# A change to a kernel

A Trainium2 kernel in raw Bass. Each change is traced through the code before it is run; then its result is given, and at the end why.

## The inputs

From the reference program:

~~~python
kernel_name = 'mk_conv_preact_d4_conv_nchw16_0a193b'
~~~

The reference program's inputs, by name, type and shape:

~~~text
x: float32 [8, 16, 128, 128]
L0_conv_w_attn: float32 [144, 48]
L0_conv_w_attn_proj: float32 [48, 48]
L0_conv_w_fc: float32 [192, 48]
L0_conv_w_fc_proj: float32 [48, 192]
L0_conv_conv_w: float32 [16, 48]
L0_conv_conv_b: float32 [16]
L1_conv_Wc: float32 [16, 16]
L1_conv_bc: float32 [16]
L1_conv_W1: float32 [16, 16]
L1_conv_b1: float32 [16]
L1_conv_W2: float32 [16, 16]
L1_conv_b2: float32 [16]
L1_conv_W3: float32 [16, 16]
L1_conv_b3: float32 [16]
L1_conv_W4: float32 [16, 16]
L1_conv_b4: float32 [16]
L2_conv_A: float32 [16, 16, 9, 6]
L2_conv_Bc: float32 [16, 16, 9, 4]
L3_conv_base_weight: float32 [16, 16, 9, 9]
L3_conv_spline_weight: float32 [16, 16, 9, 9, 8]
L3_conv_spline_scaler: float32 [16, 16, 9, 9]
L3_conv_bias_weight: float32 [16]
~~~

## The kernel

This version passes the check below. Parts that the changes do not touch are left out, as marked.

~~~python
import concourse.bass as bass
from concourse import mybir
from contextlib import ExitStack
F32 = mybir.dt.float32
BF16 = mybir.dt.bfloat16
I32 = mybir.dt.int32
ALU = mybir.AluOpType
ACT = mybir.ActivationFunctionType
AX = mybir.AxisListType
P = 128
NB, C, H, W = 8, 16, 128, 128
HW = H * W
GN_EPS = 1e-5
PW = W + 1
SUB = 509
IMG = 33 * SUB
LINE = NB * IMG
NSUB = 4
# ... lines 19 to 28 stand in the diff
CG = 4
NCG = C // CG
KROWS = len(X_PARTS) * CG * DEG + 3
assert KROWS <= P
def image_rows(t):
    return t[:, PW:PW + H * PW].rearrange("p (h w) -> p h w", w=PW)[:, :, 1:1 + W]
class Chain:
    def __init__(self, engine, sem):
        self.engine, self.sem, self.n = engine, sem, 0
    def __call__(self, instruction):
        self.n += 1
        instruction.then_inc(self.sem, 1)
        self.engine.wait_ge(self.sem, self.n)
class Norm:
    CHUNKS = 32
    def __init__(self, nc, ctx, tag):
        def sb(name, shape):
            return ctx.enter_context(nc.sbuf_tensor(f"{tag}_{name}", shape, F32))
# ... lines 47 to 57 left out
        self.sums = ctx.enter_context(nc.psum_tensor(f"{tag}_sums", [P, 2], F32))
        self.pair_in = ctx.enter_context(nc.semaphore(f"{tag}_pair_in"))
        self.own_ready = ctx.enter_context(nc.semaphore(f"{tag}_own_ready"))
        self.mean_ready = ctx.enter_context(nc.semaphore(f"{tag}_mean_ready"))
        self.spread_ready = ctx.enter_context(nc.semaphore(f"{tag}_spread_ready"))
        self.var_ready = ctx.enter_context(nc.semaphore(f"{tag}_var_ready"))
        self.std_ready = ctx.enter_context(nc.semaphore(f"{tag}_std_ready"))
    def sync_part(self, sp, pair_dram):
        sp.dma_start(self.pair[:], pair_dram).then_inc(self.pair_in, 16)
    def vector_part(self, dve, link, x, chunk_in):
# ... lines 68 to 70 left out
        for k in range(self.CHUNKS):
            chunk_in(dve, k)
            last = v.bn_stats(self.stats[:, k, :], x(k, n))
# ... lines 74 to 81 left out
        v.tensor_tensor(self.spread[:], self.own[:, 1:2], self.dev[:, 1:2],
                        ALU.add).then_inc(self.spread_ready, 1)
# ... lines 84 to 86 left out
    def tensor_part(self, pe):
# ... lines 88 to 90 left out
        t.matmul(self.sums[:, 0:1], self.pair[:], self.own[:, 0:1], start=True, stop=True).then_inc(self.mean_ready, 1)
        pe.wait_ge(self.spread_ready, 1)
        t.matmul(self.sums[:, 1:2], self.pair[:], self.spread[:], start=True, stop=True).then_inc(self.var_ready, 1)
    def scalar_part(self, act):
        act.wait_ge(self.var_ready, 1)
        self.nc.scalar.activation(self.std[:], self.sums[:, 1:2], ACT.Sqrt, bias=self.eps[:]).then_inc(self.std_ready, 1)
EMB = 3 * C
SETS = 2
F2 = SETS * EMB
HEADS, HEAD = 4, 12
SH = SETS * HEADS
CW = 8
TW = CW + 2
# ... lines 104 to 110 left out
T_WIDTHS = (3, 3, 2, 2)
C_GROUPS = {"conv": (2, "out"), "mlp": (6, "mlp"), "proj": (6, "attn")}
class Plan:
# ... lines 114 to 119 left out
        self.last = pair * NCHUNK + t - 2
        self.t_base, self.t_at = self.ring(T_GROUPS)
        self.c_base, self.c_at = self.ring(C_GROUPS)
    def ring(self, groups):
# ... lines 124 to 132 left out
        at, n = {"first": 0}, sizes[-1] if self.first else 0
        for name, (size, of) in groups.items():
# ... lines 135 to 150 left out
def norm0(nc, x, pair, g0):
    ROWS = 32
    with ExitStack() as ctx:
        def sb(name, shape, dt=F32):
            return ctx.enter_context(nc.sbuf_tensor(name, shape, dt))
        def sem(name):
            return ctx.enter_context(nc.semaphore(name))
        norm = Norm(nc, ctx, "n0")
        X = sb("n0_x", [P, HW])
        G = sb("n0_g", [P, H, W + 2])
        x_in = [sem(f"n0_x_in{k}") for k in range(8)]
        chain, ready, stored = sem("n0_chain"), sem("n0_ready"), sem("n0_stored")
# ... lines 163 to 189 left out
def layer0(nc, io, g0, x1):
    with ExitStack() as ctx:
        def sb(name, shape, dt=F32):
            return ctx.enter_context(nc.sbuf_tensor(name, shape, dt))
        def ps(name, shape):
            return ctx.enter_context(nc.psum_tensor(name, shape, F32))
        def sem(name):
            return ctx.enter_context(nc.semaphore(name))
# ... lines 198 to 206 left out
        TB = sb("a_tb", [P, F2, W + 2])
# ... lines 208 to 219 left out
        G = sb("a_g", [P, 2, 3, 512])
# ... lines 221 to 226 left out
        qps = ps("a_qps", [P, 2, 512])
# ... lines 228 to 230 left out
        tb_in, xb_in, xb_ready, stored = sem("a_tb_in"), sem("a_xb_in"), sem("a_xb_ready"), sem("a_stored")
# ... lines 232 to 239 left out
        q_made, q_read = sem("a_q_made"), sem("a_q_read")
        f_made, f_read = sem("a_f_made"), sem("a_f_read")
        c_made, c_read = sem("a_c_made"), sem("a_c_read")
# ... lines 243 to 649 left out
def layer1(nc, x1, x2, pw, pair, w1):
    TILE = 1024
    NT = HW // TILE
    LOADS = 8
    with ExitStack() as ctx:
        def sb(name, shape, dt=F32):
            return ctx.enter_context(nc.sbuf_tensor(name, shape, dt))
        def sem(name):
            return ctx.enter_context(nc.semaphore(name))
        X = sb("l1_x", [P, HW])
        with ExitStack() as ctx1:
            def sb1(name, shape, dt=F32):
                return ctx1.enter_context(nc.sbuf_tensor(name, shape, dt))
            norm = Norm(nc, ctx1, "n1")
            G = sb1("l1_g", [P, HW])
# ... lines 665 to 673 left out
            fps = ctx1.enter_context(nc.psum_tensor("l1_fps", [P, 2, 132], F32))
            gps = ctx1.enter_context(nc.psum_tensor("l1_gps", [P, 2, 2, 512], F32))
# ... lines 676 to 692 left out
            with nc.Block() as block:
# ... lines 694 to 742 left out
                def _(pe):
# ... lines 744 to 746 left out
                    for m in range(2):
                        t.matmul(fps[:, m, 0:P], mats[:, m, :], scaled[:, m, :], start=True, stop=True)
                        last = t.matmul(fps[:, m, P:P + 1], scaled[:, m, :], vecs[:, m:m + 1], start=True, stop=True)
                    last.then_inc(fold_made, 1)
                    pe.wait_ge(g_ready, 1)
                    with pe.Fori(0, NT // 2) as it:
                        for j in range(2):
                            at = it * (2 * TILE) + j * TILE
                            for m in range(2):
                                pe.wait_ge(tanh_done, it * 4 + j * 2 + m + 2)
                                for q in range(2):
                                    last = t.matmul(gps[:, m, q, :], fold[:, m, :], G[:, bass.ds(at + q * 512, 512)],
# ... lines 759 to 761 left out
                            for q in range(2):
                                last = t.matmul(ops[:, q, :], mats[:, 4, :], mix[:, j, q * 512:(q + 1) * 512],
# ... lines 764 to 781 left out
def powers(nc, ctx, X, pw, pair):
    CH = SUB
    NCH = IMG // CH
    BUF = 3
    STORES = 3 * DEG
    with ExitStack() as ctx2:
        def sb(name, shape, dt=F32):
            return ctx2.enter_context(nc.sbuf_tensor(name, shape, dt))
        def sem(name):
            return ctx2.enter_context(nc.semaphore(name))
        norm = Norm(nc, ctx2, "n2")
        GP = sb("pw_g", [P, IMG])
        up = sb("pw_up", [P, DEG - 1, CH])
        hi = sb("pw_hi", [P, BUF, DEG, CH], BF16)
        mid = sb("pw_mid", [P, BUF, DEG, CH], BF16)
        lo = sb("pw_lo", [P, BUF, DEG, CH], BF16)
# ... lines 798 to 806 left out
        stored = [sem(f"pw_stored{u}") for u in range(BUF)]
        with nc.Block() as block:
            @block.sync
            def _(sp):
                for u in range(BUF):
                    sp.sem_inc(stored[u], 16)
                norm.sync_part(sp, pair)
                lines = pw.rearrange("t c i (b n) -> t i b c n", b=NB)
                with sp.Fori(0, NCH // BUF) as it:
                    for u in range(BUF):
                        k = it * BUF + u
                        for part, (t, ready) in enumerate(((hi, hi_ready), (mid, mid_ready), (lo, lo_ready))):
                            sp.wait_ge(ready, k * DEG + DEG)
                            for i in range(DEG):
                                sp.dma_start(lines[part, i, :, :, bass.ds(k * CH, CH)], t[:, u, i, :]).then_inc(stored[u], 16)
                for u in range(BUF):
                    sp.wait_ge(stored[u], NCH // BUF * STORES * 16 + 16)
# ... lines 824 to 827 left out
            def _(dve):
# ... lines 829 to 832 left out
                v.tensor_scalar(image_rows(GP), X[:].rearrange("p (h w) -> p h w", w=W), norm.rstd[:], norm.shift[:],
                                ALU.mult, ALU.add).then_inc(padded, 1)
                dve.wait_ge(padded, 1)
                with dve.Fori(0, NCH // BUF) as it:
                  for u in range(BUF):
# ... lines 838 to 840 left out
                    for i, (a, b) in enumerate(((0, 0), (1, 0), (1, 1), (3, 0))):
                        v.tensor_tensor(up[:, i, :], of[a], of[b], ALU.mult).then_inc(up_ready, 1)
                        dve.wait_ge(up_ready, k * (DEG - 1) + i + 1)
                    for i in range(DEG):
                        dve.wait_ge(hi_ready, k * DEG + i + 1)
                        v.tensor_tensor(rest[:, i, :], of[i], hi[:, u, i, :], ALU.subtract).then_inc(rest_ready, 1)
                    dve.wait_ge(stored[u], it * (STORES * 16) + 16)
                    for i in range(DEG):
                        dve.wait_ge(mid_ready, k * DEG + i + 1)
                        v.tensor_tensor(lo[:, u, i, :], rest[:, i, :], mid[:, u, i, :], ALU.subtract).then_inc(lo_ready, 1)
# ... lines 851 to 855 left out
            def _(act):
# ... lines 857 to 859 left out
                with act.Fori(0, NCH // BUF) as it:
                  for u in range(BUF):
                    k = it * BUF + u
                    act.wait_ge(stored[u], it * (STORES * 16) + 16)
                    for i in range(DEG):
                        if i:
                            act.wait_ge(up_ready, k * (DEG - 1) + i)
                        src = up[:, i - 1, :] if i else GP[:, bass.ds(k * CH, CH)]
                        s.activation(hi[:, u, i, :], src, ACT.Copy).then_inc(hi_ready, 1)
                    for i in range(DEG):
                        act.wait_ge(rest_ready, k * DEG + i + 1)
                        s.activation(mid[:, u, i, :], rest[:, i, :], ACT.Copy).then_inc(mid_ready, 1)
# ... lines 872 to 900 stand in the diff
            return ctx.enter_context(nc.sbuf_tensor(name, shape, dt))
        def sem(name):
            return ctx.enter_context(nc.semaphore(name))
        wst = sb("l2_wst", [KROWS, 2, wcols], BF16)
        with ExitStack() as ctx0:
            raw = ctx0.enter_context(nc.sbuf_tensor("l2_raw", [KROWS, 2, wcols], F32))
            part = ctx0.enter_context(nc.sbuf_tensor("l2_part", [KROWS, wcols], BF16))
            total = ctx0.enter_context(nc.sbuf_tensor("l2_total", [KROWS, wcols], F32))
            mask = ctx0.enter_context(nc.sbuf_tensor("l2_mask", [KROWS, 3], F32))
            w_in = sem("l2_w_in")
            wchain = sem("l2_wchain")
            with nc.Block() as block:
                @block.sync
                def _(sp):
                    for k in range(2):
                        sp.dma_start(raw[:, k, :], l2w[k]).then_inc(w_in, 16)
                    sp.dma_start(mask[:], l2w[2]).then_inc(w_in, 16)
                @block.vector
                def _(dve):
                    v = nc.vector
                    link = Chain(dve, wchain)
                    dve.wait_ge(w_in, 48)
                    for k in range(2):
                        link(v.tensor_copy(part[:], raw[:, k, :]))
                        link(v.tensor_scalar(total[:], part[:], mask[:, 0:1], None, ALU.mult))
                        for m in (1, 2):
                            link(v.tensor_tensor(raw[:, k, :], raw[:, k, :], part[:], ALU.subtract))
                            link(v.tensor_copy(part[:], raw[:, k, :]))
# ... lines 929 to 968 stand in the diff
                sp.dma_start(sums[:], l2w[3]).then_inc(c_in, 16)
# ... lines 970 to 976 stand in the diff
                    for x_part, times in ((0, 3), (1, 2), (2, 1)):
                        for r in range(times):
                            for cg in range(NCG):
                                src = pw[x_part, cg * CG:(cg + 1) * CG, :, bass.ds(g * SUP, SUP)].rearrange("c i n -> (c i) n")
                                sp.dma_start(mv[rows:rows + CG * DEG, u, cg, :], src).then_inc(mv_in[u], 16)
# ... lines 982 to 1024 stand in the diff
                        return t.matmul(out, wst[:, k, n * P:(n + 1) * P], x[:, n // NPP, cols], start=True, stop=True)
                    for cg in (2 * (n - NPAIRED), 2 * (n - NPAIRED) + 1):
                        at = NPAIRED * P + cg * P
# ... lines 1028 to 1150 stand in the diff
CROWS = 4
CHN = CROWS * QW
NCK = (H + 2 + CROWS - 1) // CROWS
NOUT = H // CROWS
PARITY, QUAD = 2, NB // 2
UNIT = QUAD * CHN
GX, BSLOTS = 3, 3
assert QUAD * 32 == P and NCK == NOUT + 1
def layer3(nc, x2, out2, pair, l3w, g3, out):
    with ExitStack() as ctx:
        def sb(name, shape, dt=F32):
            return ctx.enter_context(nc.sbuf_tensor(name, shape, dt))
        def sem(name):
            return ctx.enter_context(nc.semaphore(name))
        X = sb("l3_x", [P, HW])
        wsp = sb("l3_wsp", [P, PARITY, 9, 32])
        wba = sb("l3_wba", [P, 9, NB, C])
# ... lines 1168 to 1170 left out
        with ExitStack() as ctx1:
            def sb1(name, shape, dt=F32):
                return ctx1.enter_context(nc.sbuf_tensor(name, shape, dt))
            PIECES = 8
            ROWS = H // PIECES
            norm = Norm(nc, ctx1, "n3")
            Y = sb1("l3_y", [P, 3, ROWS * PW])
            G = sb1("l3_g", [P, NCK * CROWS, QW])
            sw = sb1("l3_sw", [P, 9, 9, C])
            scaler = sb1("l3_scaler", [P, 9, 9, C])
            bw = sb1("l3_bw", [P, 9, 9, C])
            x_in = [sem(f"l3_x_in{k}") for k in range(PIECES)]
            w_in = sem("l3_w_in")
            added, chain = sem("l3_added"), sem("l3_chain")
            zeroed, g_ready, g_stored = sem("l3_zeroed"), sem("l3_g_ready"), sem("l3_g_stored")
            with nc.Block() as block:
                @block.sync
                def _(sp):
                    for k in range(PIECES):
                        n = HW // PIECES
# ... lines 1191 to 1198 stand in the diff
                            for t, src in ((sw, l3w[0]), (scaler, l3w[1]), (bw, l3w[2]), (place, l3w[3]), (cbias, l3w[4]),
                                           (mask, l3w[5])):
                                sp.dma_start(t[:], src).then_inc(w_in, 16)
                    for k in range(PIECES):
                        sp.wait_ge(g_ready, k + 1)
                        lo = k * ROWS // CROWS
                        hi = lo + ROWS // CROWS if k < PIECES - 1 else NCK
                        for j in range(QUAD):
                            to = g3[lo:hi, :, :, j, :].rearrange("k e c n -> (e c) k n")
                            src = G[32 * j:32 * j + 32, lo * CROWS:hi * CROWS, :].rearrange("p (k r) w -> p k (r w)", r=CROWS)
                            sp.dma_start(to, src).then_inc(g_stored, 16)
                    sp.wait_ge(g_stored, PIECES * QUAD * 16)
                @block.gpsimd
                def _(pool):
# ... lines 1213 to 1215 left out
                    g.memset(G[:, H + 1:, :], 0.0).then_inc(zeroed, 1)
                    g.memset(G[:, 1:H + 1, 0:1], 0.0).then_inc(zeroed, 1)
                    g.memset(G[:, 1:H + 1, W + 1:], 0.0).then_inc(zeroed, 1)
                @block.vector
                def _(dve):
                    v = nc.vector
                    link = Chain(dve, chain)
                    def piece_in(e, k):
# ... lines 1224 to 1230 left out
                        v.tensor_tensor(xk, xk, yk, ALU.add).then_inc(added, 1)
                        e.wait_ge(added, p + 1)
                        if p == 3:
# ... lines 1234 to 1240 left out
                            for b in range(NB):
                                last = v.tensor_scalar(wba[:, :, b, :], sw[:, 0, :, :], mask[:, b:b + 1], None, ALU.mult)
# ... lines 1243 to 1246 left out
                    for k in range(PIECES):
                        v.tensor_scalar(G[:, 1 + k * ROWS:1 + (k + 1) * ROWS, 1:1 + W], x3[:, k * ROWS:(k + 1) * ROWS, :],
                                        norm.rstd[:], norm.shift[:], ALU.mult, ALU.add).then_inc(g_ready, 1)
# ... lines 1250 to 1257 left out
        S = sb("l3_s", [P, BSLOTS, CHN])
# ... lines 1259 to 1262 left out
        ops = ctx.enter_context(nc.psum_tensor("l3_ops", [P, 2, 512], F32))
# ... lines 1264 to 1269 left out
        o_made, o_done, stored = sem("l3_o_made"), sem("l3_o_done"), sem("l3_o_stored")
        NUNIT = NCK * PARITY
        outv = out.rearrange("b c h w -> (b c) (h w)")
        with nc.Block() as block:
            @block.sync
            def _(sp):
                def store(k):
                    sp.wait_ge(o_done, k + 1)
                    sp.dma_start(outv[:, k * 512:(k + 1) * 512], X[:, k * 512:(k + 1) * 512]).then_inc(stored, 16)
                for n in range(NUNIT):
# ... lines 1280 to 1282 left out
                    src = g3[k, e].rearrange("c j n -> c (j n)").unsqueeze(0).broadcast_to([SPLINE, C, UNIT])
# ... lines 1284 to 1294 left out
            def _(act):
                s_ = nc.scalar
# ... lines 1297 to 1319 left out
            def _(dve):
# ... lines 1321 to 1329 left out
                def finish(k):
                    x = X[:, k * 512:(k + 1) * 512]
                    dve.wait_ge(o_made, k + 1)
                    v.scalar_tensor_tensor(x, ops[:, k % 2, :], cbias[:], x, ALU.add, ALU.add).then_inc(o_done, 1)
                slopes(0)
                for n in range(NUNIT):
# ... lines 1336 to 1339 left out
                    v.tensor_tensor(a2[:, n % 2, :], a2[:, n % 2, :], na[:, n % 2, :], ALU.mult).then_inc(a3_done, 1)
                    dve.wait_ge(b2_done, n + 1)
                    dve.wait_ge(nb_done, n + 1)
                    v.tensor_tensor(b2[:, n % 2, :], b2[:, n % 2, :], gx[:, n % GX, :], ALU.mult).then_inc(b3_done, 1)
# ... lines 1344 to 1348 left out
            def _(pool):
                g_ = nc.gpsimd
                for n in range(NUNIT):
# ... lines 1352 to 1354 left out
                    if e == 0 and k >= BSLOTS:
                        pool.wait_ge(o_made, k - BSLOTS + 1)
                    at = k % BSLOTS * CHN
# ... lines 1358 to 1360 left out
            def _(pe):
# ... lines 1362 to 1370 left out
                for k in range(NOUT):
                    bank = ops[:, k % 2, :]
# ... lines 1373 to 1378 left out
                    for dy in range(3):
                        for to, n, row in pieces(k, dy):
                            for dx in range(3):
                                t.matmul(rows_out[:, to:to + n, :], wba[:, 3 * dy + dx, :, :].rearrange("p b f -> p (b f)"),
                                         silu[:, row:row + n, dx:dx + W], start=first, stop=False, skip_group_check=True)
                                first = False
                    for e in range(PARITY):
                        pe.wait_ge(bases, PARITY * (k + 1) + e + 1)
                        base = B[:, e].rearrange("p j (r w) -> p j r w", w=QW)
                        for dy in range(3):
                            for to, n, row in pieces(k, dy):
                                for dx in range(3):
                                    for j in range(QUAD):
                                        last = t.matmul(rows_out[32 * j:32 * j + 32, to:to + n, :], wsp[:, e, 3 * dy + dx, :],
                                                        base[:, j, row:row + n, dx:dx + W], start=False,
                                                        stop=e == 1 and dy == 2 and dx == 2, skip_group_check=True)
                    last.then_inc(o_made, 1)
def build(nc, io, stages=(0, 1, 2, 3)):
    nc.disable_value_cache = True
    def dram(name, shape, dt=F32):
        return nc.dram_tensor(name, shape, dt, kind="Internal").ap()
# ... lines 1400 to 1406 stand in the diff
        g0 = dram("g0", (P, H, W + 2))
        norm0(nc, x, io["pair"], g0)
        layer0(nc, io, g0, x1)
# ... lines 1410 to 1416 stand in the diff
               g3, io["out"])
def lay_out(inputs):
    import numpy as np
    def diagonal(m, times):
        rows, cols = m.shape
        full = np.zeros((times * rows, times * cols), m.dtype)
        for k in range(times):
            full[k * rows:(k + 1) * rows, k * cols:(k + 1) * cols] = m
        return full
    a = {k: np.ascontiguousarray(v) for k, v in inputs.items()}
    f32 = np.float32
    got = {"x": a["x"]}
    got["pair"] = diagonal(np.full((2, 2), 0.5, f32), P // 2)
    wa = a["L0_conv_w_attn"]
    order = np.array([c * 3 + i for i in range(3) for c in range(C)])
    qkv = np.zeros((2, 48, 3, 2, 48), f32)
# ... lines 1433 to 1450 left out
    for name, src in (("w2_p", a["L2_conv_A"]), ("w2_q", a["L2_conv_Bc"])):
# ... lines 1452 to 1457 left out
        for cg in range(NCG):
            for c in range(CG):
                w = full[:, cg * CG + c]
                for j in range(len(X_PARTS)):
                    rows = slice(j * CG * DEG + c * DEG, j * CG * DEG + (c + 1) * DEG)
                    for k, p in enumerate(AROUND):
                        paired[rows, cg, k // 2, c, k % 2, :] = w[:, p, 1:].T
                    centre[rows, cg, (cg % 2) * CG + c, :] = w[:, CENTER, 1:].T
                for k, p in enumerate(AROUND):
                    paired[-3:, cg, k // 2, c, k % 2, :] = w[:, p, 0]
                centre[-3:, cg, (cg % 2) * CG + c, :] = w[:, CENTER, 0]
        got[name] = np.ascontiguousarray(np.concatenate([paired.reshape(KROWS, -1), centre.reshape(KROWS, -1)], axis=1))
    mask = np.zeros((KROWS, 3), f32)
    for j, part in enumerate(A_PARTS):
        mask[j * CG * DEG:(j + 1) * CG * DEG, part] = 1
    mask[-3:] = np.eye(3)
    got["w2_mask"] = mask
    sums = np.zeros((P, 2, 32), f32)
# ... lines 1476 to 1483 stand in the diff
    sc = a["L3_conv_spline_scaler"].transpose(1, 2, 3, 0)
    got["w3_scaler"] = np.ascontiguousarray(np.broadcast_to(sc, (SPLINE,) + sc.shape).reshape(P, 9, 9, C))
    bw = a["L3_conv_base_weight"].transpose(1, 2, 3, 0)
    got["w3_base"] = np.ascontiguousarray(np.broadcast_to(bw, (NB,) + bw.shape).reshape(P, 9, 9, C))
    got["w3_mask"] = np.repeat(np.eye(NB, dtype=f32), C, axis=0)
    got["w3_place"] = np.repeat(3.5 - np.arange(SPLINE), C).astype(f32).reshape(P, 1)
    got["w3_bias"] = np.tile(a["L3_conv_bias_weight"], NB).reshape(P, 1)
    return got
def kernel(**inputs):
    import numpy as np
    import concourse.bacc as bacc
# ... lines 1495 to 1497 left out
    io = {k: nc.dram_tensor(f"in_{k}", v.shape, mybir.dt.from_np(v.dtype), kind="ExternalInput").ap() for k, v in arrays.items()}
    io["out"] = nc.dram_tensor("out_x", (NB, C, H, W), F32, kind="ExternalOutput").ap()
    build(nc, io)
    r = run_bass_kernel_spmd(nc, [{f"in_{k}": v for k, v in arrays.items()}], core_ids=[0])
    return r.results[0]["out_x"]
~~~

## The check

Each version is built for the chip and then run in the instruction-level simulator with its race detector on. The run must end, and the outputs must be finite and agree with the reference within bounds. A version can fail by a data race, a semaphore race, a deadlock, NaN or inf, wrong values, a read of memory that it has not written, or a refusal by the build. The simulator fills memory that was never written with NaN and refuses most reads of bytes that still belong to an earlier tile.

## Change 1, to the kernel above

~~~diff
--- before.py
+++ after.py
@@ -19,10 +19,12 @@
 SUP = NSUB * SUB
 NSUP = LINE // SUP
 SLOTS = 3
-assert IMG >= (H + 2) * PW + 1 and NSUP * SUP == LINE and NSUP % SLOTS == 0
+assert IMG >= (H + 2) * PW + 1 and NSUP * SUP == LINE and NSUP % SLOTS == 0 and NSUP % 2 == 0
 OFFS = [dy * PW + dx for dy in (-1, 0, 1) for dx in (-1, 0, 1)]
 CENTER = 4
 AROUND = [n for n in range(9) if n != CENTER]
+MARGIN = 256
+assert MARGIN >= max(OFFS)
 X_PARTS = [0, 0, 0, 1, 1, 2]
 A_PARTS = [0, 1, 2, 0, 1, 0]
 DEG = 5
@@ -872,29 +874,33 @@
 NPP = len(AROUND) // 2
 NPAIRED = NCG * NPP
 NBLK = NPAIRED + 2
+NPAIR2 = NBLK // 2
+CPAIR = NPAIR2 - 1
 BODY = 6
 SUBS = BODY * NSUB
-STEPS = SUBS * NBLK
-Q_BANKS, P_BANKS, A_RING, R_RING = 2, 3, 18, 9
-assert NBLK % Q_BANKS == 0 and NBLK % P_BANKS == 0 and NBLK % A_RING == 0 and NBLK % R_RING == 0
-ABS_DVE = {3, 7, 11, 15}
-SQ_DVE = {4, 5, 12, 13}
-LAG_ROOT, LAG_SQ, LAG_P, LAG_MUL, LAG_SUM, LAG_COPY = 3, 4, 7, 8, 10, 11
-SHIFT_FROM, SHIFT_EVERY = 2 * NBLK - 10, 5
-COPY_OUT = SHIFT_FROM + 7 * SHIFT_EVERY + 3
+STEPS = SUBS * NPAIR2
+Q_PAIRS, P_BANKS, A_PAIRS, GROUP = 2, 3, 12, 3
+assert NPAIR2 % GROUP == 0 and A_PAIRS % GROUP == 0 and STEPS % A_PAIRS == 0 and STEPS % Q_PAIRS == 0 and 2 * STEPS % P_BANKS == 0
+CYCLE = 2 * NPAIR2
+ABS_DVE = {1, 4, 7, 11, 15}
+SQ_DVE = {5}
+LAG_ROOT, LAG_SQ, LAG_P, LAG_MUL, LAG_SUM, LAG_COPY, LAG_LATE = 1, 6, 6, 7, 9, 10, 11
 LOADED = SLOTS * NSUB * NBLK
+LEAD = 2 * SUP
+FRONT = SUP + MARGIN
+SHIFTED = len(AROUND) * 16
 def run_steps(engine, step):
-    for s in range(LAG_COPY):
+    for s in range(LAG_LATE):
         step(0, s)
     with engine.Fori(0, NSUP // BODY) as it:
-        for s in range(LAG_COPY, LAG_COPY + STEPS):
+        for s in range(LAG_LATE, LAG_LATE + STEPS):
             step(it, s)
 def among(members, s):
-    return (s // NBLK) * len(members) + sum(n <= s % NBLK for n in members)
-def layer2(nc, pw, l2w, out2):
-    all_blocks = set(range(NBLK))
-    abs_act = all_blocks - ABS_DVE
-    sq_pool = all_blocks - SQ_DVE
+    return (s // CYCLE) * len(members) + sum(n <= s % CYCLE for n in members)
+def layer2(nc, pw, l2w, planes, out2):
+    everyone = set(range(CYCLE))
+    abs_act = everyone - ABS_DVE
+    sq_pool = everyone - SQ_DVE
     wcols = NPAIRED * P + NCG * P
     with ExitStack() as ctx:
         def sb(name, shape, dt=F32):
@@ -929,40 +935,44 @@
                             link(v.scalar_tensor_tensor(total[:], part[:], mask[:, m:m + 1], total[:], ALU.mult, ALU.add))
                         link(v.tensor_copy(wst[:, k, :], total[:]))
         sums = sb("l2_sums", [P, 2, 32])
-        pick = sb("l2_pick", [P, len(AROUND), 32])
+        pick = sb("l2_pick", [P, 32])
         mv = sb("l2_mv", [KROWS, SLOTS, NCG, SUP], BF16)
-        A = sb("l2_a", [P, A_RING, SUB])
-        R = sb("l2_r", [P, R_RING, SUB])
-        S = sb("l2_s", [P, SLOTS, SUP])
+        A = sb("l2_a", [P, 2 * A_PAIRS, SUB])
+        R = sb("l2_r", [P, NPAIRED, SUB])
+        RC = sb("l2_rc", [P, NSUB, 2, SUB])
+        S = sb("l2_s", [P, 2, SUP])
+        SH = sb("l2_sh", [P, 2, SUP])
+        CS = sb("l2_cs", [P, 3, SUB])
         O = sb("l2_o", [P, 2, SUB])
-        qps = ctx.enter_context(nc.psum_tensor("l2_qps", [P, Q_BANKS, 512], F32))
+        qps = ctx.enter_context(nc.psum_tensor("l2_qps", [P, 2 * Q_PAIRS, 512], F32))
         pps = ctx.enter_context(nc.psum_tensor("l2_pps", [P, P_BANKS, 512], F32))
-        sps = ctx.enter_context(nc.psum_tensor("l2_sps", [P, 512], F32))
-        ops = ctx.enter_context(nc.psum_tensor("l2_ops", [P, 2, 512], F32))
+        aux = ctx.enter_context(nc.psum_tensor("l2_aux", [P, 512], F32))
         c_in = sem("l2_c_in")
         mv_in = [sem(f"l2_mv_in{k}") for k in range(SLOTS)]
         cleared = sem("l2_cleared")
-        q_made = sem("l2_q_made")
-        p_made = sem("l2_p_made")
+        q_made, p_made = sem("l2_q_made"), sem("l2_p_made")
         abs_a, abs_v = sem("l2_abs_a"), sem("l2_abs_v")
         root_done = sem("l2_root_done")
         sq_v, sq_p = sem("l2_sq_v"), sem("l2_sq_p")
         mul_done = sem("l2_mul_done")
         summed = sem("l2_summed")
-        s_copied = sem("l2_s_copied")
-        o_made = sem("l2_o_made")
-        o_copied = sem("l2_o_copied")
+        s_copied, s_stored = sem("l2_s_copied"), sem("l2_s_stored")
+        sh_in = [sem("l2_sh_in0"), sem("l2_sh_in1")]
+        c_made, c_copied = sem("l2_c_made"), sem("l2_c_copied")
+        o_made, o_added = sem("l2_o_made"), sem("l2_o_added")
         stored = [sem("l2_stored0"), sem("l2_stored1")]
         def wait_abs(e, it, s):
-            if s % NBLK in ABS_DVE:
-                e.wait_ge(abs_v, it * (SUBS * len(ABS_DVE)) + among(ABS_DVE, s))
+            if s % CYCLE in ABS_DVE:
+                e.wait_ge(abs_v, it * (STEPS // CYCLE * len(ABS_DVE)) + among(ABS_DVE, s))
             else:
-                e.wait_ge(abs_a, it * (SUBS * len(abs_act)) + among(abs_act, s))
+                e.wait_ge(abs_a, it * (STEPS // CYCLE * len(abs_act)) + among(abs_act, s))
         def wait_square(e, it, s):
-            s |= 1
-            for members, done in ((SQ_DVE, sq_v), (sq_pool, sq_p)):
-                if s % NBLK in members:
-                    e.wait_ge(done, it * (SUBS * len(members)) + among(members, s))
+            if s % CYCLE in SQ_DVE:
+                e.wait_ge(sq_v, it * (STEPS // CYCLE * len(SQ_DVE)) + among(SQ_DVE, s))
+            else:
+                e.wait_ge(sq_p, it * (STEPS // CYCLE * len(sq_pool)) + among(sq_pool, s))
+        def pair_of(t, s):
+            return t[:, 2 * (s % A_PAIRS):2 * (s % A_PAIRS) + 2, :]
         with nc.Block() as block:
             @block.sync
             def _(sp):
@@ -970,7 +980,12 @@
                 sp.dma_start(pick[:], l2w[4]).then_inc(c_in, 16)
                 sp.sem_inc(stored[0], 16)
                 sp.sem_inc(stored[1], 16)
-                sp.wait_ge(cleared, 3)
+                sp.sem_inc(sh_in[0], SHIFTED)
+                sp.wait_ge(cleared, 5)
+                edges = ((0, SUP), (SUP, FRONT), (FRONT + LINE, FRONT + LINE + MARGIN))
+                for k, (lo, hi) in enumerate(edges):
+                    sp.dma_start(planes[:, lo:hi], S[:, 0, 0:hi - lo]).then_inc(s_stored, 16)
+                    sp.wait_ge(s_stored, 16 * (k + 1))
                 def load(g, u, made):
                     sp.wait_ge(p_made, made)
                     rows = 0
@@ -982,43 +997,61 @@
                             rows += CG * DEG
                 def load_supertile(g, u):
                     load(g, u % SLOTS, (g + 1) * (NBLK * NSUB))
-                def store(n, bank):
-                    sp.wait_ge(o_copied, n + 1 + 1)
+                def store_planes(g, k):
+                    sp.wait_ge(s_copied, g * NSUB + NSUB)
+                    sp.dma_start(planes[:, bass.ds(g * SUP + FRONT, SUP)], S[:, k, :]).then_inc(s_stored, 16)
+                def load_shifted(v, k, planes_stored):
+                    sp.wait_ge(s_stored, planes_stored)
+                    sp.wait_ge(o_made, v + 2)
+                    for n, tap in enumerate(AROUND):
+                        at = v * SUP + (FRONT + OFFS[tap])
+                        sp.dma_start(SH[C * n:C * n + C, k, :], planes[C * n:C * n + C, bass.ds(at, SUP)]).then_inc(sh_in[k], 16)
+                def store(v, bank):
+                    sp.wait_ge(o_added, v + 3)
                     for j in range(NSUB):
-                        sp.dma_start(out2[:, bass.ds(n * SUP + j * SUB, SUB)], O[32 * j:32 * j + C, bank, :]).then_inc(stored[bank], 16)
+                        sp.dma_start(out2[:, bass.ds(v * SUP + (LEAD + j * SUB), SUB)], O[32 * j:32 * j + C, bank, :]).then_inc(stored[bank], 16)
                 for g in range(SLOTS):
                     load_supertile(g, g)
                 with sp.Fori(0, NSUP // BODY - 1) as it:
                     for u in range(BODY):
-                        load_supertile(it * BODY + u + SLOTS, u)
-                        store(it * BODY + u, (u + 1) % 2)
-                for g in range(NSUP - BODY, NSUP + 1):
+                        g = it * BODY + u
+                        store_planes(g, u % 2)
+                        load_supertile(g + SLOTS, u)
+                        load_shifted(g - 1, (u + 1) % 2, it * (BODY * 16) + 16 * (u + 1) + 48)
+                        store(g - 2, u % 2)
+                for g in range(NSUP - BODY, NSUP):
+                    store_planes(g, g % 2)
                     if g + SLOTS < NSUP:
                         load_supertile(g + SLOTS, g)
                     elif g + SLOTS == NSUP:
                         load(0, 0, (NSUP + 1) * NBLK * NSUB)
-                    store(g, (g + 1) % 2)
-                sp.wait_ge(stored[0], NSUP // 2 * NSUB * 16 + 16)
-                sp.wait_ge(stored[1], (NSUP // 2 + 1) * NSUB * 16 + 16)
+                    load_shifted(g - 1, (g + 1) % 2, 16 * (g + 1) + 48)
+                    store(g - 2, g % 2)
+                load_shifted(NSUP - 1, 1, 16 * NSUP + 48)
+                store(NSUP - 2, 0)
+                store(NSUP - 1, 1)
+                for bank in range(2):
+                    sp.wait_ge(stored[bank], (NSUP // 2 + 1) * NSUB * 16 + 16)
             @block.gpsimd
             def _(pool):
                 g = nc.gpsimd
+                g.memset(S[:, 0, :], 0.0).then_inc(cleared, 1)
                 g.memset(mv[:], 1.0).then_inc(cleared, 1)
-                g.memset(S[:], 0.0).then_inc(cleared, 1)
+                g.memset(SH[:], 0.0).then_inc(cleared, 1)
+                g.memset(CS[:], 0.0).then_inc(cleared, 1)
                 g.memset(O[:], 0.0).then_inc(cleared, 1)
-                pool.wait_ge(cleared, 3)
+                pool.wait_ge(cleared, 5)
                 def step(it, s):
                     m = s - LAG_SQ
-                    if m >= 0 and m % 2 == 0 and m % NBLK in sq_pool:
-                        a = A[:, m % A_RING:m % A_RING + 2, :]
-                        pool.wait_ge(root_done, it * STEPS + m + 2)
-                        g.tensor_tensor(a, a, a, ALU.mult).then_inc(sq_p, 2)
+                    if m >= 0 and m % CYCLE in sq_pool:
+                        a = pair_of(A, m)
+                        pool.wait_ge(root_done, it * STEPS + m // GROUP * GROUP + GROUP)
+                        g.tensor_tensor(a, a, a, ALU.mult).then_inc(sq_p, 1)
                 run_steps(pool, step)
             @block.tensor
             def _(pe):
                 t = nc.tensor
-                def product(k, s, out):
-                    sub, n = divmod(s, NBLK)
+                def product(k, sub, n, out):
                     cols = slice((sub % NSUB) * SUB, (sub % NSUB + 1) * SUB)
                     x = mv[:, (sub // NSUB) % SLOTS]
                     if n < NPAIRED:
@@ -1028,123 +1061,162 @@
                         last = t.matmul(out, wst[:, k, at:at + P], x[:, cg, cols],
                                         start=cg % 2 == 0, stop=cg % 2 == 1)
                     return last
-                def shifted_sum(k, bank, slot):
+                def gather(k):
                     for j in range(NSUB):
-                        a = 0
-                        while a < SUB:
-                            src = j * SUB + OFFS[AROUND[k]] + a
-                            where, src = src // SUP, src % SUP
-                            n = min(SUB - a, SUP - src)
-                            last = t.matmul(ops[32 * j:32 * j + 32, bank, a:a + n], pick[:, k, :],
-                                            S[:, (slot + where) % SLOTS, src:src + n],
-                                            start=False, stop=k == len(AROUND) - 1, skip_group_check=True)
-                            a += n
-                    if k == len(AROUND) - 1:
-                        last.then_inc(o_made, 1)
+                        last = t.matmul(aux[32 * j:32 * j + 32, 0:SUB], pick[:], SH[:, k, j * SUB:(j + 1) * SUB],
+                                        start=True, stop=True, skip_group_check=True)
+                    last.then_inc(o_made, 1)
                 pe.sem_inc(p_made, LOADED)
-                pe.sem_inc(summed, R_RING)
+                pe.sem_inc(summed, 2)
+                pe.sem_inc(c_made, 1)
+                pe.sem_inc(o_made, 1)
                 pe.wait_ge(c_in, 32)
-                pe.wait_ge(cleared, 3)
-                for j in range(NSUB):
-                    t.matmul(ops[32 * j:32 * j + 32, 1, 0:SUB], sums[:, 0, :], S[:, 2, 0:SUB], start=True, stop=False,
-                             skip_group_check=True)
+                pe.wait_ge(cleared, 5)
                 def step(it, s):
-                    sub, n = divmod(s, NBLK)
+                    sub, n = divmod(s, NPAIR2)
                     if n == 0 and sub % NSUB == 0:
                         u = sub // NSUB
                         pe.wait_ge(mv_in[u % SLOTS], (it * (BODY // SLOTS) + u // SLOTS + 1) * (6 * NCG * 16))
-                    if s >= Q_BANKS:
-                        wait_abs(pe, it, s - Q_BANKS)
-                    product(1, s, qps[:, s % Q_BANKS, 0:SUB]).then_inc(q_made, 1)
+                    if s >= Q_PAIRS:
+                        wait_abs(pe, it, s - Q_PAIRS)
+                    for h in range(2):
+                        last = product(1, sub, 2 * n + h, qps[:, 2 * (s % Q_PAIRS) + h, 0:SUB])
+                    last.then_inc(q_made, 1)
                     m = s - LAG_P
                     if m >= 0:
-                        pe.wait_ge(mul_done, it * STEPS + m - P_BANKS + 1 + A_RING)
-                        product(0, m, pps[:, m % P_BANKS, 0:SUB]).then_inc(p_made, 1)
+                        sub, n = divmod(m, NPAIR2)
+                        for h in range(2):
+                            pe.wait_ge(mul_done, it * (2 * STEPS) + 2 * m + h - P_BANKS + 1 + 2 * A_PAIRS)
+                            product(0, sub, 2 * n + h, pps[:, (2 * m + h) % P_BANKS, 0:SUB]).then_inc(p_made, 1)
                     m = s - LAG_SUM
                     if m < 0:
                         return
-                    sub, n = divmod(m, NBLK)
+                    sub, n = divmod(m, NPAIR2)
                     u, j = divmod(sub, NSUB)
-                    if n < NPAIRED and n % NPP == NPP - 1:
-                        pe.wait_ge(mul_done, it * STEPS + m + 1 + A_RING)
-                        if n == NPP - 1:
-                            pe.wait_ge(s_copied, it * SUBS + sub + 1)
-                        for pp in range(NPP):
-                            last = t.matmul(sps[32 * pp:32 * pp + 32, 0:SUB], sums[:, 0, :],
-                                            R[:, (m - NPP + 1 + pp) % R_RING, :], start=n == NPP - 1,
-                                            stop=n == NPAIRED - 1, skip_group_check=True)
-                        last.then_inc(summed, NPP)
-                    if n >= NPAIRED:
-                        pe.wait_ge(mul_done, it * STEPS + m + 1 + A_RING)
-                        if n == NPAIRED and j == 0:
-                            pe.wait_ge(o_copied, it * BODY + u + 1)
-                        t.matmul(ops[32 * j:32 * j + 32, u % 2, 0:SUB], sums[:, 1, :], R[:, m % R_RING, :],
-                                 start=n == NPAIRED, stop=False, skip_group_check=True).then_inc(summed, 1)
-                    k, odd = divmod(m % (NBLK * NSUB) - SHIFT_FROM, SHIFT_EVERY)
-                    if 0 <= k < len(AROUND) and not odd:
-                        if k == 0:
-                            pe.wait_ge(s_copied, it * SUBS + u * NSUB + 1 + 1)
-                        shifted_sum(k, (u + 1) % 2, (u - 1) % SLOTS)
+                    if n in (3, 7):
+                        if n == 3:
+                            if j == 0:
+                                pe.wait_ge(c_copied, it * BODY + u + 3)
+                            elif j == 3:
+                                pe.wait_ge(o_added, it * BODY + u + 1)
+                            else:
+                                pe.wait_ge(s_copied, it * SUBS + sub)
+                        pe.wait_ge(mul_done, it * (2 * STEPS) + 2 * (m + 1) + 2 * A_PAIRS)
+                        for b in range(2 * n - 6, 2 * n + 2):
+                            pp = b % NPP
+                            last = t.matmul(aux[32 * pp:32 * pp + 32, 0:SUB], sums[:, 0, :], R[:, b, :], start=b < NPP,
+                                            stop=b >= NPAIRED - NPP, skip_group_check=True)
+                        last.then_inc(summed, 1)
+                    m -= 1
+                    if m < 0:
+                        return
+                    sub, n = divmod(m, NPAIR2)
+                    u, j = divmod(sub, NSUB)
+                    if n == CPAIR and j == 2:
+                        pe.wait_ge(s_copied, it * SUBS + sub + 1)
+                        pe.wait_ge(sh_in[u % 2], (it * (BODY // 2) + (u + 1) // 2 + (u + 1) % 2) * SHIFTED)
+                        gather(u % 2)
+                    if n == CPAIR and j == 3:
+                        pe.wait_ge(s_copied, it * SUBS + sub + 1)
+                        pe.wait_ge(mul_done, it * (2 * STEPS) + 2 * (m + 1) + 2 * A_PAIRS)
+                        for h in range(2):
+                            for i in range(NSUB):
+                                last = t.matmul(aux[32 * i:32 * i + 32, 0:SUB], sums[:, 1, :], RC[:, i, h, :],
+                                                start=h == 0, stop=h == 1, skip_group_check=True)
+                        last.then_inc(c_made, 1)
                 run_steps(pe, step)
-                pe.wait_ge(s_copied, NSUP * NSUB + 1)
-                for k in range(len(AROUND)):
-                    shifted_sum(k, 1, (BODY - 1) % SLOTS)
+                for k in range(2):
+                    if k == 0:
+                        pe.wait_ge(c_copied, NSUP + 3)
+                        pe.wait_ge(sh_in[0], (NSUP // 2 + 1) * SHIFTED)
+                    else:
+                        pe.wait_ge(o_added, NSUP + 1)
+                        pe.wait_ge(sh_in[1], (NSUP // 2 + 1) * SHIFTED)
+                    gather(k)
             @block.vector
             def _(dve):
                 v = nc.vector
-                dve.sem_inc(mul_done, A_RING)
+                dve.sem_inc(mul_done, 2 * A_PAIRS)
+                dve.wait_ge(cleared, 5)
+                def add(k, c, made, copied, done):
+                    dve.wait_ge(o_made, made + 1)
+                    dve.wait_ge(c_copied, copied)
+                    dve.wait_ge(stored[k], done + 16)
+                    v.tensor_tensor(O[:, k, :], aux[:, 0:SUB], CS[:, c, :], ALU.add).then_inc(o_added, 1)
                 def step(it, s):
-                    if s % NBLK in ABS_DVE:
+                    if s % CYCLE in ABS_DVE:
                         dve.wait_ge(q_made, it * STEPS + s + 1)
-                        dve.wait_ge(mul_done, it * STEPS + s + 1)
-                        v.tensor_scalar(A[:, s % A_RING, :].bitcast(I32), qps[:, s % Q_BANKS, 0:SUB].bitcast(I32),
-                                        0x7FFFFFFF, None, ALU.bitwise_and).then_inc(abs_v, 1)
+                        dve.wait_ge(mul_done, it * (2 * STEPS) + 2 * (s + 1))
+                        q = qps[:, 2 * (s % Q_PAIRS):2 * (s % Q_PAIRS) + 2, 0:SUB]
+                        v.tensor_scalar(pair_of(A, s).bitcast(I32), q.bitcast(I32), 0x7FFFFFFF, None,
+                                        ALU.bitwise_and).then_inc(abs_v, 1)
                     m = s - LAG_SQ
-                    if m >= 0 and m % 2 == 0 and m % NBLK in SQ_DVE:
-                        a = A[:, m % A_RING:m % A_RING + 2, :]
-                        dve.wait_ge(root_done, it * STEPS + m + 2)
-                        v.tensor_tensor(a, a, a, ALU.mult).then_inc(sq_v, 2)
+                    if m >= 0 and m % CYCLE in SQ_DVE:
+                        a = pair_of(A, m)
+                        dve.wait_ge(root_done, it * STEPS + m // GROUP * GROUP + GROUP)
+                        v.tensor_tensor(a, a, a, ALU.mult).then_inc(sq_v, 1)
                     m = s - LAG_MUL
                     if m >= 0:
+                        sub, n = divmod(m, NPAIR2)
+                        u, j = divmod(sub, NSUB)
                         wait_square(dve, it, m)
-                        dve.wait_ge(p_made, it * STEPS + m + 1 + LOADED)
-                        dve.wait_ge(summed, it * STEPS + m + 1)
-                        v.tensor_tensor(R[:, m % R_RING, :], pps[:, m % P_BANKS, 0:SUB], A[:, m % A_RING, :],
-                                        ALU.mult).then_inc(mul_done, 1)
+                        if n == CPAIR:
+                            if j == 0:
+                                dve.wait_ge(c_made, it * BODY + u + 1)
+                        elif n % 4 == 0:
+                            dve.wait_ge(summed, it * (2 * SUBS) + 2 * sub + n // 4 + 1)
+                        for h in range(2):
+                            dve.wait_ge(p_made, it * (2 * STEPS) + 2 * m + h + 1 + LOADED)
+                            to = RC[:, j, h, :] if n == CPAIR else R[:, 2 * n + h, :]
+                            v.tensor_tensor(to, pps[:, (2 * m + h) % P_BANKS, 0:SUB], pair_of(A, m)[:, h, :],
+                                            ALU.mult).then_inc(mul_done, 1)
+                    m = s - LAG_LATE
+                    if m < 0:
+                        return
+                    sub, n = divmod(m, NPAIR2)
+                    u, j = divmod(sub, NSUB)
+                    if n == CPAIR and j == 2:
+                        add(u % 2, (u + 1) % 3, it * BODY + u + 1, it * BODY + u + 2, (it * (BODY // 2) + u // 2) * (NSUB * 16))
                 run_steps(dve, step)
+                add(0, (NSUP - 2) % 3, NSUP + 1, NSUP + 2, NSUP // 2 * (NSUB * 16))
+                add(1, (NSUP - 1) % 3, NSUP + 2, NSUP + 3, NSUP // 2 * (NSUB * 16))
             @block.scalar
             def _(act):
                 s_ = nc.scalar
-                act.sem_inc(s_copied, 1)
-                act.sem_inc(o_copied, 1)
-                def copy_out(bank, n, done):
-                    act.wait_ge(o_made, n + 1)
-                    act.wait_ge(stored[bank], done + 16)
-                    s_.activation(O[:, bank, :], ops[:, bank, 0:SUB], ACT.Copy).then_inc(o_copied, 1)
-                act.wait_ge(cleared, 3)
+                act.sem_inc(c_copied, 3)
+                act.wait_ge(cleared, 5)
                 def step(it, s):
-                    if s % NBLK in abs_act:
+                    if s % CYCLE in abs_act:
                         act.wait_ge(q_made, it * STEPS + s + 1)
-                        act.wait_ge(mul_done, it * STEPS + s + 1)
-                        s_.activation(A[:, s % A_RING, :], qps[:, s % Q_BANKS, 0:SUB], ACT.Abs).then_inc(abs_a, 1)
+                        act.wait_ge(mul_done, it * (2 * STEPS) + 2 * (s + 1))
+                        q = qps[:, 2 * (s % Q_PAIRS):2 * (s % Q_PAIRS) + 2, 0:SUB]
+                        s_.activation(pair_of(A, s), q, ACT.Abs).then_inc(abs_a, 1)
                     m = s - LAG_ROOT
-                    if m >= 0 and m % 2 == 0:
-                        a = A[:, m % A_RING:m % A_RING + 2, :]
-                        wait_abs(act, it, m)
-                        wait_abs(act, it, m + 1)
-                        s_.activation(a, a, ACT.Abs_reciprocal_sqrt, bias=1.0).then_inc(root_done, 2)
+                    if m >= 0 and m % GROUP == GROUP - 1:
+                        at = 2 * ((m - GROUP + 1) % A_PAIRS)
+                        a = A[:, at:at + 2 * GROUP, :]
+                        for k in range(GROUP):
+                            wait_abs(act, it, m - k)
+                        s_.activation(a, a, ACT.Abs_reciprocal_sqrt, bias=1.0).then_inc(root_done, GROUP)
                     m = s - LAG_COPY
                     if m < 0:
                         return
-                    sub, n = divmod(m, NBLK)
+                    sub, n = divmod(m, NPAIR2)
                     u, j = divmod(sub, NSUB)
-                    if n == NPAIRED - 1:
-                        act.wait_ge(summed, it * STEPS + m + 1 + R_RING)
-                        s_.activation(S[:, u % SLOTS, j * SUB:(j + 1) * SUB], sps[:, 0:SUB], ACT.Copy).then_inc(s_copied, 1)
-                    if m % (NBLK * NSUB) == COPY_OUT:
-                        copy_out((u + 1) % 2, it * BODY + u, (it * (BODY // 2) + u // 2) * (NSUB * 16))
+                    if n == 7:
+                        act.wait_ge(summed, it * (2 * SUBS) + 2 * (sub + 1) + 2)
+                        if j == 0:
+                            act.wait_ge(s_stored, it * (BODY * 16) + 16 * (u + 2))
+                        s_.activation(S[:, u % 2, j * SUB:(j + 1) * SUB], aux[:, 0:SUB], ACT.Copy).then_inc(s_copied, 1)
+                    m = s - LAG_LATE
+                    if m < 0:
+                        return
+                    sub, n = divmod(m, NPAIR2)
+                    u, j = divmod(sub, NSUB)
+                    if n == CPAIR and j == 3:
+                        act.wait_ge(c_made, it * BODY + u + 2)
+                        s_.activation(CS[:, u % 3, :], aux[:, 0:SUB], ACT.Copy).then_inc(c_copied, 1)
                 run_steps(act, step)
-                copy_out(1, NSUP, NSUP // 2 * NSUB * 16)
 SPLINE = 8
 GRID_STEP = 2.0 / 5
 QW = W + 2
@@ -1191,8 +1263,8 @@
                         sp.dma_start(X[:, k * n:(k + 1) * n], x2[:, k * n:(k + 1) * n]).then_inc(x_in[k], 16)
                         if k >= 3:
                             sp.wait_ge(added, k - 2)
-                        at = SUP + PW + k * ROWS * PW
-                        rows = out2[:, SUP:].rearrange("c (b n) -> b c n", b=NB)[:, :, at - SUP:at - SUP + ROWS * PW]
+                        at = PW + k * ROWS * PW
+                        rows = out2[:, LEAD:].rearrange("c (b n) -> b c n", b=NB)[:, :, at:at + ROWS * PW]
                         sp.dma_start(Y[:, k % 3, :], rows).then_inc(x_in[k], 16)
                         if k == 1:
                             norm.sync_part(sp, pair)
@@ -1400,7 +1472,8 @@
     x1 = dram("x1", (P, HW))
     x2 = dram("x2", (P, HW))
     pw = dram("pw", (3, C, DEG, LINE), BF16)
-    out2 = dram("out2", (C, SUP + LINE))
+    planes = dram("planes", (P, FRONT + LINE + MARGIN))
+    out2 = dram("out2", (C, LEAD + LINE))
     g3 = dram("g3", (NCK, PARITY, C, QUAD, CHN))
     x = io["x"].rearrange("b c h w -> (b c) (h w)")
     if 0 in stages:
@@ -1410,7 +1483,7 @@
     if 1 in stages:
         layer1(nc, x1 if 0 in stages else x, x2, pw, io["pair"], (io["w1_mats"], io["w1_vecs"]))
     if 2 in stages:
-        layer2(nc, pw, (io["w2_p"], io["w2_q"], io["w2_mask"], io["w2_sums"], io["w2_pick"]), out2)
+        layer2(nc, pw, (io["w2_p"], io["w2_q"], io["w2_mask"], io["w2_sums"], io["w2_pick"]), planes, out2)
     if 3 in stages:
         layer3(nc, x2, out2, io["pair"],
                (io["w3_spline"], io["w3_scaler"], io["w3_base"], io["w3_place"], io["w3_bias"], io["w3_mask"]),
@@ -1476,8 +1549,8 @@
     sums[np.arange(P), 0, np.arange(P) % 32] = 1
     sums[np.arange(P), 1, np.arange(P) % C] = 1
     got["w2_sums"] = sums
-    pick = np.zeros((P, len(AROUND), 32), f32)
-    pick[np.arange(P), np.arange(P) // C, np.arange(P) % C] = 1
+    pick = np.zeros((P, 32), f32)
+    pick[np.arange(P), np.arange(P) % C] = 1
     got["w2_pick"] = pick
     sw = a["L3_conv_spline_weight"].transpose(4, 1, 2, 3, 0)
     got["w3_spline"] = np.ascontiguousarray(sw.reshape(P, 9, 9, C))
~~~

### Trace

1. The hunks, in order.
- Constants: `NPAIR2`=9, `CPAIR`=8, `STEPS`=216, `A_PAIRS`=12, `P_BANKS`=3, `GROUP`=3, `CYCLE`=18, new lags, `LEAD`=4072, `FRONT`=2292, `SHIFTED`=8*16=128.
- Buffers: `A` has 24 rows, `R` 16, and `RC`, `SH`, `CS` are new; `S` has 2 slots. PSUM is `qps` 4 banks, `pps` 3, `aux` 1.
- Sync: zero edges of DRAM `planes`, `store_planes`, `load_shifted`, `store` two supertiles late.
- Pool, PE, DVE, ACT: work by pairs; `aux` is shared by tap sums, the gather and the centre sum.
- layer3, `build`, `lay_out`: `LEAD` offset, `planes`, a 2-D `pick`.

2. Space and shapes. In bytes per partition: `wst` 10240, `sums` and `pick` 384, `mv` 48864, `A` 48864, `R` 32576, `RC`, `S` and `SH` 16288 each, `CS` 6108, `O` 4072, in all 199972. The Trainium skill's SBUF page gives about 208 KiB (212992) usable, so it fits. PSUM is 4+3+1 = 8 banks, exactly full. `NSUP`=66, 66/6=11, and 216 divides by 12, 2, 3 and 18, and 432 by 3, so all rings keep phase across trips.

3. Does the A ring hold? Pair s overwrites pair s-12; the wait `2 * (s + 1)` with 24 initial counts means 2(s-11) multiplications, through pair s-12. For `pps`, index i waits for 24+i-2, so product i-3 has been consumed. `qps` pair s follows the abs of s-2. The root at m=11 covers rows 18..23 and waits on abs 9, 10, 11; a square waits for `m // GROUP * GROUP + GROUP`, the end of its group. Each closes.

4. R and RC reuse. `summed` starts at 2 and gains 2 per sub. At sub 5, n=0 the wait is 11 = 2+8+1: sub 4's first sum, which reads R[0:8]. At n=4 it is 12, the second. RC at j=0 needs `c_made` u+1, which is supertile u-1's centre sum after the initial 1. Ordered.

5. Is `aux` overwritten while somebody reads it? PE order within a supertile is taps j=0, 1, 2, gather, taps j=3, centre. Taps j=0 wait `c_copied` u+3 (initial 3 plus u copies); j=1 and j=2 wait `s_copied` sub; the gather waits `s_copied` sub+1; j=3 waits `o_added` u+1; the centre waits `s_copied` sub+1. Every writer has the previous reader's count, so there is neither an overwrite nor a bank conflict. Start flags fall on separate 32-partition quadrants (`b < NPP`, `h == 0`, one per j in the gather); the PSUM page of the Trainium skill has first_mm clear a bank by written quadrants, so the groups do not disturb each other.

6. Shifted planes. The sum leaves tap k at row 16k+o, since block k//2 sits at 32*(k//2) and the column is (k%2)*16+o. This matches `SH[C * n:C * n + C]`, and `pick` adds rows by p%16. At g, SP loads v=g-1 into slot (g+1)%2 and PE gathers slot g%2, so v=g-2. `sh_in` at u=0 asks 1*128 (the seed), u=1 asks 1 (load at g=0), u=2 asks 2 (seed and g=1), u=5 asks 3; the next trip's u=0 asks 4 (seed, g=1, 3, 5). The load waits `o_made` g+1, reached by the gather at g-1, the last reader of that slot.

7. Bytes of `planes`. v=-1 reads columns from 126 to 2422; the edges cover 0..2292 and supertile 0 is stored by then (`s_stored` 64). v=65 ends 130 past the line, inside the 256 zero margin. For every g the wait 16(g+1)+48 includes the store of g, whose first 130 columns are needed. A later store of g+1 lies outside that read.

8. ACT's wait on S looks one short: at g=0 it asks `s_stored` 32, while the third edge DMA still reads `S[:, 0, 0:256]` and finishes only at 48. Can the copy overtake it? SP executes `sp.wait_ge(s_stored, 16 * (k + 1))` with k=2, so 48, before the first `load_supertile`; PE waits on `mv_in`, DVE on PE, PE's sum on DVE and ACT on `summed`. The copy is therefore ordered after it. For g=2, 64 is the store of g=0, correct. SP also waits for each store before the next, so no two increments mix.

9. CS and O. `add` at g reads CS[(g+1)%3] = CS[(g-2)%3] with `c_copied` g+2, which is centre v=g-2. Overwriting that slot at g+1 follows `c_made`, behind PE's wait for `o_added` of the earlier add. O bank g%2 waits for g//2 stores of 64 plus 16. At g=0, 1 the memset SH and CS serve, written before `cleared` 5.

10. Could the engines lock? By step number: mul m runs at m+7, its product at m+6, its square at m+6, its root at latest m+3. P of m, h=1 needs mul m-1, h=0, of the same DVE step; DVE reaches it after abs(s), whose Q PE issues earlier in that step, so there is no circle. The gather comes at PE step 36g+36, after ACT step 36g+35; add at 36g+37; taps j=3 at 36g+39. Centre at 36g+45, ACT copy at 36g+46, next taps at 36g+48. SP iteration g-1 needs ACT step 36g+8, well before the gather at 36g+36. `load_supertile` needs product step 36g+41, far ahead of step 36(g+3).

11. The tail. Prologue plus loop give 2387 steps, so late work ends at pair 2375. Extra Q pairs read `mv` slot 0, loaded a 23rd time (wait 10*2+2+1 = 23). PE then waits `c_copied` 69 and `sh_in[0]` 34*128 (seed plus 33), gathers 64, then `o_added` 67 and gathers 65. DVE's adds ask `o_made` 68 and 69; SP asks `o_added` 67 and 68; each bank ends at 34*64+16. All counts are met.

12. Operands and layer3. ACT and DVE read two-bank PSUM slices and write SBUF; Pool touches SBUF only. The add takes one PSUM input and one SBUF input. `out2` now begins at 4072 and layer3 skips `LEAD`; v=-2 writes from 0 and v=65 ends at LEAD+LINE. In the DMAs the negative v only appears inside an offset whose total is non-negative.

13. No fault was found. The riskiest new access is ACT's first write of S against the third edge DMA, closed by SP's wait for 48 ahead of every load; the shared `aux` bank comes next, closed by the waits of step 5. The forecast is a pass, with a remaining doubt about lowering the negative offset expressions.

Verdict before the run: it passes the check (chance of passing: 86 in 100).

### Result

The version passed the check. It also gave the right result on a Trainium2 chip.

## Why change 1 passed

A near version failed with a data race:

~~~text
RaceCondition: Single-core race (core 0)
WRITE(l2_s) without proper synchronization with prior op READ(l2_s) that updates l2_edged to 16, but this WRITE only waited on l2_edged >= 0. The prior op is SDMA packets on HWDGE queue of SP (qSPDynamicHW) engines 0,1,2,3,4,5,6,7,8,9,10,11,12,13,14,15 (#589 on engine 0).
Prior Instruction I-15973 :  SP DMACopy wait:S[l2_cleared]>=5 out=[dt.float32@planes_set:[[136924, 128], [1, 2036]]] in=[dt.float32@l2_s_set:[[4072, 128], [1, 2036]]] queue=qSPDynamicHW mode=Copy oob_is_err=True cce_op=AluOpType.bypass single_packet=False ant_dge_precooked=True  update:S[l2_edged]+=16
[cut]
~~~

From that version to this one (the hunks that bear on the fault; 3 others are left out):

~~~diff
--- before.py
+++ after.py
@@ -981,10 +981,10 @@
                 sp.sem_inc(stored[0], 16)
                 sp.sem_inc(stored[1], 16)
-                sp.sem_inc(s_stored, 32)
                 sp.sem_inc(sh_in[0], SHIFTED)
                 sp.wait_ge(cleared, 5)
-                sp.dma_start(planes[:, 0:SUP], S[:, 0, :]).then_inc(edged, 16)
-                sp.dma_start(planes[:, SUP:FRONT], S[:, 0, 0:MARGIN]).then_inc(edged, 16)
-                sp.dma_start(planes[:, FRONT + LINE:], S[:, 0, 0:MARGIN]).then_inc(edged, 16)
+                edges = ((0, SUP), (SUP, FRONT), (FRONT + LINE, FRONT + LINE + MARGIN))
+                for k, (lo, hi) in enumerate(edges):
+                    sp.dma_start(planes[:, lo:hi], S[:, 0, 0:hi - lo]).then_inc(s_stored, 16)
+                    sp.wait_ge(s_stored, 16 * (k + 1))
                 def load(g, u, made):
                     sp.wait_ge(p_made, made)
@@ -1013,5 +1013,4 @@
                 for g in range(SLOTS):
                     load_supertile(g, g)
-                sp.wait_ge(edged, 48)
                 with sp.Fori(0, NSUP // BODY - 1) as it:
                     for u in range(BODY):
@@ -1208,5 +1207,5 @@
                         act.wait_ge(summed, it * (2 * SUBS) + 2 * (sub + 1) + 2)
                         if j == 0:
-                            act.wait_ge(s_stored, it * (BODY * 16) + 16 * (u + 1))
+                            act.wait_ge(s_stored, it * (BODY * 16) + 16 * (u + 2))
                         s_.activation(S[:, u % 2, j * SUB:(j + 1) * SUB], aux[:, 0:SUB], ACT.Copy).then_inc(s_copied, 1)
                     m = s - LAG_LATE
~~~

The easiest place to break is the first reuse of `S[:, 0, :]`: three DMAs read its zeros into `planes`, and ACT later overwrites it with `ACT.Copy`. The rule, from the skill's DMA page, is that only a DMA's full completion count shows it has finished. Here `sp.wait_ge(s_stored, 16 * (k + 1))` makes SP wait for 16, 32 and 48 before the first `load_supertile`. The copy depends on those loads through `mv_in`, the products, the multiplications and `summed`, so it follows all three reads. ACT's own wait at the first supertile, `16 * (u + 2)`, is 32 and covers two of the three directly.

In the near version the DMAs raised `edged`, and `sp.wait_ge(edged, 48)` stood after the three first loads, so the chain through the loads did not contain it. `sp.sem_inc(s_stored, 32)` already met ACT's first wait of 16. The message says just that: the write "only waited on l2_edged >= 0", and the prior read, of 2036 columns, is the first edge DMA. The printed part of the message does not name the writer; it is likely ACT's first copy into `S`. What that race would do on a chip was not run.

The trace in hindsight. The forecast was right. Step 8 decided it: the first copy asks 32 while the third read finishes at 48, and SP's wait for 48 before any load closes the gap through `mv_in` and `summed`. Step 7 and step 9 counts also recount: columns 126 to 2422, the first shifted load at 64, and `c_copied` g+2. One clause of step 9 is false: at g=1 the gather reads `SH` slot 1 as loaded for v=-1 at g=0, as step 6 itself says, so the memset `SH` serves only at g=0, while the memset `CS` serves at both; the forecast does not rest on it. The pass settles the doubt of step 13 about negative offset expressions, since the build and the chip run both succeeded. No step rested on left-out lines.

To carry over. When a buffer's initial contents are sent out by DMA and the buffer is then reused, check that the first overwrite is behind the full completion count of every such DMA, directly or through a chain that starts after the wait. A pre-seeded semaphore or a wait placed after the loads that start the chain does not do this.
